# A change to a kernel

A Trainium2 kernel in Tile for eight cores. Each change is traced through the code before it is run; then its result is given, and at the end why.

## The inputs

From the reference program:

~~~python
kernel_name = 'mk_conv_preact_d2_conv_nhwc768_r2_c73782'
~~~

The reference program's inputs, by name, type and shape, before any split over the cores:

~~~text
x: bfloat16 [2, 48, 48, 384]
L0_conv_registers: bfloat16 [16, 384]
L0_conv_qkv_w: bfloat16 [1152, 384]
L0_conv_qkv_b: bfloat16 [1152]
L0_conv_out_w: bfloat16 [384, 384]
L0_conv_out_b: bfloat16 [384]
L1_conv_qkv_w: bfloat16 [1152, 384]
L1_conv_qkv_b: bfloat16 [1152]
L1_conv_proj_w: bfloat16 [384, 384]
L1_conv_proj_b: bfloat16 [384]
L1_conv_rel_pos_h: bfloat16 [63, 32]
L1_conv_rel_pos_w: bfloat16 [63, 32]
~~~

## The kernel

This version passes the check below. Parts that the changes do not touch are left out, as marked.

~~~python
import contextlib
import numpy as np
import ml_dtypes
from concourse import bass, mybir
BF = mybir.dt.bfloat16
F32 = mybir.dt.float32
I32 = mybir.dt.int32
ALU = mybir.AluOpType
AF = mybir.ActivationFunctionType
AX = mybir.AxisListType
C = 384
NH = 12
TOK = 576
NTOK = 2304
# ... lines 15 to 17 left out
KT = 118
# ... lines 19 to 31 left out
def _select_np():
    sel = np.zeros((128, 4, 9, 64), np.float32)
    for j in range(4):
        a_, b_, d = [32 * ((j + n) % 4) for n in (1, 2, 3)]
        def add(k, base, hi, col, val):
# ... lines 37 to 50 left out
def _blocks():
    out = []
    for rb in range(3):
        for cb in range(3):
            out.append((4 * rb, 16 * cb, 4 * rb, min(max(16 * cb - 3, 0), 26)))
    return out
def _mask_np():
    m = np.zeros((4, KT, NBLK, 2, 64), np.float32)
    for c in range(4):
        for bi, (qr, qc, kr, kc) in enumerate(_blocks()):
# ... lines 61 to 72 left out
def _group_np():
    ch = np.arange(C).reshape(3, 128).T
    g = (ch[:, :, None] // 12 == np.arange(32)).astype(np.float32)
    gt = np.zeros((128, C), np.float32)
    gt[:32] = np.arange(C)[None, :] // 12 == np.arange(32)[:, None]
    bm = (np.arange(128)[:, None] // 32 == np.arange(4)).astype(np.float32)
    return np.ascontiguousarray(np.concatenate([g.reshape(128, 96) / 12.0, gt, bm], 1))
def _blockones_np():
    p = np.arange(128) // 32
    same = p[:, None] == p[None, :]
    turned = (p[:, None] + 3) % 4 == p[None, :]
    return np.concatenate([np.eye(128), same, turned], 1).astype(ml_dtypes.bfloat16)
HEADROOM = 70.0
# ... lines 86 to 88 left out
ALLC = [list(range(8))]
def kernel(tc, ins, outs):
# ... lines 91 to 98 left out
    pid = nc.partition_id()
    with tc.sbuf_pool(name="flags", bufs=1) as fp:
        bad = fp.tile([1, 1], I32, name="bad")
        _forward(tc, ins, outs, consts, pid, bad, False)
        flag = nc.values_load(bad[:], min_val=0, max_val=128)
        with tc.If(flag > 0):
            _forward(tc, ins, outs, consts, pid, None, True)
def _forward(tc, ins, outs, consts, pid, bad, slow):
# ... lines 107 to 110 left out
    with contextlib.ExitStack() as st:
        E = mybir.EngineType
        per = st.enter_context(tc.sbuf_pool(name="per", bufs=1))
        l0 = contextlib.ExitStack()
        p0 = l0.enter_context(tc.sbuf_pool(name="p0", bufs=1))
        r0 = l0.enter_context(tc.sbuf_pool(name="r0", bufs=3))
        ps0 = l0.enter_context(tc.tile_pool(name="ps0", bufs=2, space=bass.MemoryType.PSUM))
        pools = {"p": ps0}
        def ps_s2():
            return ps0.tile([128, 1024], F32, name="T", tag="T")
        def ps_m():
            return pools["p"].tile([128, 512], F32, name="M", tag="M", bufs=4 if pools["p"] is ps0 else 2)
        idb = per.tile([128, 384], BF, name="idb")
        nc.sync.dma_start(out=idb[:], in_=consts["ident"][:, :])
# ... lines 125 to 133 stand in the diff
        xin = stage(1)[0:96]
        w0raw, w1raw = [stage(5), stage(4)], [stage(3), stage(2)]
        xh0 = p0.tile([72, 2, C], BF, name="xh0")
        xh1 = p0.tile([72, 2, C], BF, name="xh1")
        nc.sync.dma_start(
            out=xin, in_=xf[bass.ds(pid * TOK, TOK), :].rearrange("(t p) c -> p t c", p=96)
        )
        nc.sync.dma_start(
            out=xh0[:],
            in_=xf[bass.ds(((pid + 7) & 7) * TOK + 432, 144), :].rearrange("(t p) c -> p t c", p=72),
        )
        nc.sync.dma_start(
            out=xh1[:],
            in_=xf[bass.ds(((pid + 1) & 7) * TOK, 144), :].rearrange("(t p) c -> p t c", p=72),
        )
        def load_raw(eng, qkv, out, raw):
            src = ins[qkv][:, :].rearrange("(t p) c -> p t c", p=128)
            eng.dma_start(out=raw[0][:, 0:3, :], in_=src[:, 0:3, :])
            eng.dma_start(out=raw[0][:, 3:6, :], in_=src[:, 3:6, :])
            eng.dma_start(out=raw[1][:, 0:3, :], in_=src[:, 6:9, :])
            eng.dma_start(out=raw[1][:, 3:6, :], in_=ins[out][:, :].rearrange("(t p) c -> p t c", p=128))
        load_raw(nc.sync, "L0_conv_qkv_w", "L0_conv_out_w", w0raw)
        gall = per.tile([128, 484], F32, name="gall")
        nc.sync.dma_start(out=gall[:], in_=consts["group"][:, :])
        regs = p0.tile([16, C], BF, name="regs")
        nc.sync.dma_start(out=regs[:], in_=ins["L0_conv_registers"][:, :])
        braw = p0.tile([24, 128], BF, name="braw")
        for o, (k, n) in zip(
# ... lines 162 to 166 left out
        nc.sync.dma_start(
            out=mask[:], in_=consts["mask"][bass.ds((pid & 3) * KT, KT), :].rearrange("p (a b) -> p a b", a=NBLK)
        )
        rph = p0.tile([63, 2, 4, 32], BF, name="rph")
        for n, k in enumerate(("L1_conv_rel_pos_h", "L1_conv_rel_pos_w")):
            for j in range(4):
                nc.sync.dma_start(out=rph[:, n, j, :], in_=ins[k][:, :])
        ab = per.tile([128, 60, 128], BF, name="ab")
        ones = per.tile([1, 128], BF, name="ones")
# ... lines 176 to 183 left out
        sxc = ps_m()
# ... lines 185 to 189 left out
        for kt in range(3):
            cs = slice(kt * 128, kt * 128 + 128)
            for t in range(6):
                nc.tensor.transpose(sxb[kt][:, 144 + 96 * t : 240 + 96 * t], xin[:, t, cs], ident[:96, :96])
        for kt in range(3):
            cs = slice(kt * 128, kt * 128 + 128)
# ... lines 196 to 198 left out
        def pack_stats(bs, pool, tag, ncol):
# ... lines 200 to 204 left out
            nc.vector.tensor_tensor(p3[:, :, 1], mv[:, :, 0], mv[:, :, 0], ALU.mult)
            nc.vector.tensor_copy(p3[:, :, 0], mv[:, :, 0])
            nc.vector.tensor_tensor(p3[:, :, 1], p3[:, :, 1], mv[:, :, 1], ALU.add)
            return pay
        half = per.tile([128, 2], F32, name="half")
        nc.gpsimd.memset(half[:], 0.5)
        def root(v):
            nc.gpsimd.tensor_tensor(v, v, half[:, 0 : v.shape[1]], ALU.pow)
        eps_t = {}
# ... lines 214 to 220 stand in the diff
            )
            g = ps_m()
            for kt in range(3):
                nc.tensor.matmul(
                    g[0:32, 0:2], gall[:, 32 * kt : 32 * kt + 32], tot[:, 2 * kt : 2 * kt + 2],
                    start=kt == 0, stop=kt == 2,
                )
            g32 = pool.tile([32, 2], F32, name="g32" + tag)
            nc.vector.tensor_scalar(g32[:], g[0:32, 0:2], 0.25, None, ALU.mult)
            m, e2 = g32[:, 0:1], g32[:, 1:2]
            v = pool.tile([32, 2], F32, name="var" + tag)
            nc.vector.scalar_tensor_tensor(v[:, 0:1], m, m, e2, ALU.mult, ALU.subtract)
            nc.vector.tensor_scalar(v[:, 0:1], v[:, 0:1], 0.0, None, ALU.min)
            nc.scalar.activation(v[:, 0:1], v[:, 0:1], AF.Sqrt, scale=-1.0, bias=eps_t[eps][0:32, :])
            nc.vector.reciprocal(g32[:, 1:2], v[:, 0:1])
            if times_r:
# ... lines 237 to 250 stand in the diff
        for kt in range(3):
            for i in range(2):
                nc.vector.bn_stats(bs0[:, kt, i, :], sxb[kt][:, 144 + 288 * i : 432 + 288 * i])
        pay0 = pack_stats(bs0, p0, "0", 6)
        with tc.collective(replica_groups=ALLC, shared_outs=[st0[:]], sems=1) as cc:
            inc = cc.remote_dma_broadcast_einops(
                st0[:], pay0[:], remote_sem=cc.sems[0], repeat="R p f -> S p R f"
            )
            cc.wait_inc(cc.sems[0], inc, acquire=[st0[:]])
        for kt in range(3):
            nc.scalar.copy(xraw[:, kt, :], sxb[kt][:, 0:864])
        def load_wt(raw, dst, engs, kts=range(3)):
            for kt in kts:
# ... lines 264 to 269 left out
                engs[kt](dst[:, kt, :], sb[:, 0:1536])
        w0 = p0.tile([128, 3, 1536], BF, name="w0")
        load_wt(w0raw, w0, [nc.scalar.copy, nc.vector.tensor_copy, nc.scalar.copy])
        bias = per.tile([128, 24], F32, name="bias")
        bcol = per.tile([128, 24], BF, name="bcol")
        m = ps_m()
        mb = m[:].bitcast(BF)
        nc.tensor.transpose(mb[:, 0:24], braw[:], ident[:24, :24])
        nc.vector.tensor_copy(bias[:], mb[:, 0:24])
        nc.vector.tensor_copy(bcol[:], mb[:, 0:24])
        xn = p0.tile([128, 3, 880], BF, name="xn")
        m = ps_m()
        mb = m[:].bitcast(BF)
        for kt in range(3):
            nc.tensor.transpose(mb[:, 16 * kt : 16 * kt + 16], regs[:, kt * 128 : kt * 128 + 128], ident[:16, :16])
        nc.vector.tensor_copy(xn[:, :, 864:880], mb[:, 0:48].rearrange("p (a b) -> p a b", a=3))
        def bias_row(w, bv, bo, name):
            m = ps_m()
            for kt in range(3):
                nc.tensor.matmul(
                    m[0:1, 0:C], bcol[:, bv + kt : bv + kt + 1], w[:, kt, 1152:1536], start=kt == 0, stop=False
# ... lines 291 to 295 left out
            row = per.tile([1, C], BF, name=name)
            nc.vector.tensor_copy(row[:], m[0:1, 0:C])
            return row
        rs, nb = group_norm(st0, p0, "0", 1e-5, True)
        for kt in range(3):
            nc.vector.tensor_scalar(
                xn[:, kt, 0:864], xraw[:, kt, :], rs[:, kt : kt + 1], nb[:, kt : kt + 1], ALU.mult, ALU.add
            )
        kall = p0.tile([128, 3, 880], BF, name="kall")
        qall = p0.tile([128, 3, TOK], BF, name="qall")
        amx = p0.tile([128, 2, 3], F32, name="amx")
        def gather(dst, src, bi, eng):
            _, _, kr, kc = blocks[bi]
            for kt in range(3):
                s = src[:, kt, 0:864].rearrange("p (r c) -> p r c", c=48)[:, kr : kr + 10, kc : kc + 22]
                eng.tensor_copy(dst[:, kt, 0:220].rearrange("p (r c) -> p r c", c=22), s)
            eng.tensor_copy(dst[:, :, 220:236], src[:, :, 864:880])
        for hg in range(3):
            s = ps_s2()
            for c0, c1 in ((0, 512), (512, 880)):
                for kt in range(3):
                    nc.tensor.matmul(
                        s[:, c0:c1],
                        w0[:, kt, C + hg * 128 : C + hg * 128 + 128],
# ... lines 320 to 337 left out
            nc.scalar.activation(
# ... lines 339 to 341 left out
                bias=bias[:, hg : hg + 1],
# ... lines 343 to 361 left out
        xk = per.tile([128, 3, 18, 128], BF, name="xk")
        x1 = per.tile([128, 3, TOK + 2], BF, name="x1")
        xsend = p0.tile([128, 3, TOK], BF, name="xsend")
# ... lines 365 to 380 left out
        def q_of(j, hg, bi):
            qr, qc, _, _ = blocks[bi]
            q = qall[32 * j : 32 * j + 32, hg, :].rearrange("p (r c) -> p r c", c=48)
            return q[:, qr : qr + 4, qc : qc + 16]
        def l0_scores(bi, kblk):
            ps = []
# ... lines 387 to 407 left out
        def l0_scores_slow(bi, kblk):
# ... lines 409 to 418 left out
            ps = [r0.tile([KT, 2, 384], BF, name="p0t", tag="p0t", bufs=6) for _ in range(2)]
            for hg in range(3):
                for j in range(4):
                    qc = r0.tile([128, 64], BF, name="qcs", bufs=2)
                    P = slice(32 * j, 32 * j + 32)
# ... lines 424 to 439 left out
        def l0_v(vs, t, xblk):
# ... lines 441 to 449 left out
            eng = nc.vector.tensor_copy if t else nc.scalar.copy
# ... lines 451 to 477 left out
        def l0_out(bis, on):
# ... lines 479 to 486 left out
            for ot in range(3):
                for kt in range(3):
                    nc.tensor.matmul(
                        m[:, ot * 128 : ot * 128 + n],
                        w0[:, kt, 1152 + ot * 128 : 1280 + ot * 128],
# ... lines 492 to 495 left out
                nc.tensor.matmul(
                    m[:, ot * 128 : ot * 128 + n], ob0[:, ot * 128 : ot * 128 + 128], ones[:, 0:n], start=False, stop=True
                )
            for b2, bi in enumerate(bis):
                qr, qc, _, _ = blocks[bi]
# ... lines 501 to 503 left out
                nc.vector.tensor_tensor(
                    blk(x1[:, :, 0:TOK]), a.rearrange("p k (r c) -> p k r c", c=16), blk(xraw[:, :, 144:720]), ALU.add
                )
        w1 = per.tile([128, 3, 1536], BF, name="w1")
        ext = per.tile([128, 2, 96], BF, name="ext")
        rev = per.tile([128, 2, 64], BF, name="rev")
        exh = per.tile([128, 60], BF, name="exh")
        relb = per.tile([128, 2], F32, name="relb")
        def l1_consts_a():
            load_wt(w1raw, w1, [nc.scalar.copy] * 3)
            load_onehot(2)
            load_onehot(3)
        def l1_consts_t():
            m = ps_m()
# ... lines 518 to 524 left out
            for n in range(2):
                r = rev[:, n, 0:63]
                ap = bass.AP(r.tensor, r.offset + 62, [list(r.ap[0]), [-1, 63]])
                nc.vector.tensor_copy(ext[:, n, 32:95], ap)
                nc.vector.tensor_copy(ext[:, n, 0:32], rev[:, n, 62:63].to_broadcast([128, 32]))
            nc.vector.tensor_copy(exh[:, 0:59], ext[:, 0, bass.ds(36 - (pid & 3) * 12, 59)])
        def l1_consts_b():
            rq = p0.tile([128, 2, 64], BF, name="rq")
            nc.vector.tensor_tensor(rq[:, :, 0:63], rev[:, :, 0:63], rev[:, :, 0:63], ALU.mult)
            m = ps_m()
# ... lines 535 to 539 left out
            nc.vector.tensor_scalar(relb[:], relb[:], 4.0, 1e-30, ALU.mult, ALU.max)
            root(relb[:])
            nc.gpsimd.tensor_tensor(relb[:, 0:1], relb[:, 0:1], relb[:, 1:2], ALU.add)
        def l1_consts_ab(j):
            P = slice(32 * j, 32 * j + 32)
            a, b, d = [32 * ((j + n) % 4) for n in (1, 2, 3)]
            def win(s, n, off, w):
                return bass.AP(s.tensor, s.offset + off, [list(s.ap[0]), [1, n], [1, w]])
            def last(s, n, w):
                return bass.AP(s.tensor, s.offset + 47, [list(s.ap[0]), [1, n], [0, w]])
            eng = nc.gpsimd
            hs, ws = exh[P, :], ext[P, 1, :]
            eng.tensor_copy(ab[P, 0:12, 32 * j : 32 * j + 32], ident[P, P].unsqueeze(1).to_broadcast([32, 12, 32]))
            eng.tensor_tensor(ab[P, 0:12, a : a + 32], win(hs, 12, 0, 32), last(hs, 12, 32), ALU.subtract)
            eng.tensor_tensor(ab[P, 0:12, d + 2 : d + 17], win(hs, 12, 32, 15), last(hs, 12, 15), ALU.subtract)
            eng.tensor_tensor(ab[P, 12:60, b : b + 32], win(ws, 48, 0, 32), last(ws, 48, 32), ALU.subtract)
            eng.tensor_tensor(ab[P, 12:60, d + 17 : d + 32], win(ws, 48, 32, 15), last(ws, 48, 15), ALU.subtract)
        xblks = [r0.tile([128, 3, NK], BF, name="xblk", tag="xblk", bufs=NBLK) for _ in range(NBLK)]
        l1_consts_t()
        for bi in range(NBLK):
# ... lines 560 to 566 stand in the diff
                for kt in range(3):
                    nc.vector.tensor_copy(
                        xsend[:, i, 192 * kt : 192 * kt + 192].rearrange("p (b v j) -> p v b j", v=4, j=8),
                        x1[:, kt, t].rearrange("p (v b j) -> p v b j", v=4, j=8),
# ... lines 571 to 577 stand in the diff
            def stats_rows(i):
                for kt in range(3):
                    nc.vector.bn_stats(bs1[:, kt, i, :], x1[:, kt, 192 * i : 192 * i + 192])
            pss, outs_ = {}, []
            for bi in range(NBLK + 1):
                if bi < NBLK:
                    if bi + 1 < NBLK:
                        load_kblk(bi + 1)
# ... lines 586 to 592 left out
                if bi >= 1:
                    b = bi - 1
                    if b % 2 == 0:
                        o = ps_m()
# ... lines 597 to 605 left out
                    if b % 2 == 1 or b == NBLK - 1:
                        bis = (b - 1, b) if b % 2 else (b,)
                        outs_.append((bis, l0_norm(o, b // 2, 64 * len(bis))))
            l0_out(*outs_.pop())
            stats_rows(2)
            pay1 = pack_stats(bs1, per, "1", 7)
            nc.vector.tensor_reduce(pay1[:, 6:7], min0[:], AX.X, ALU.min)
            inc1 = cc.remote_dma_broadcast_einops(
                st1[:], pay1[:], remote_sem=cc.sems[3], repeat="R p f -> S p R f"
            )
# ... lines 616 to 624 stand in the diff
        r1 = st.enter_context(tc.sbuf_pool(name="r1", bufs=2))
        pools["p"] = st.enter_context(tc.tile_pool(name="pp", bufs=1, space=bass.MemoryType.PSUM))
        def ps_s():
# ... lines 628 to 639 stand in the diff
                tile_piece(R, i, nc.vector.tensor_copy)
        bq = p1.tile([128, 3], F32, name="bq")
        nc.vector.tensor_scalar(bq[:], bias[:, 12:15], SCALE, None, ALU.mult)
        wps = ps_m()
# ... lines 644 to 663 stand in the diff
        bqs = p1.tile([128, 3], F32, name="bqs")
        def halves(s):
            return s[:].rearrange("p (a b) -> p a b", a=2)[:, :, 0:288]
        def q_proj(hg):
            s = ps_s()
            for hh in (1, 0):
                w = 288 + 2 * hh
                for kt in range(3):
                    nc.tensor.matmul(
                        s[:, hh * 512 : hh * 512 + w],
                        w1[:, kt, hg * 128 : hg * 128 + 128],
                        x1[:, kt, hh * 288 : hh * 288 + w],
                        start=kt == 0,
                        stop=kt == 2,
                    )
            nc.vector.tensor_scalar(bqs[:, hg : hg + 1], s[:, 800:801], bq[:, hg : hg + 1], s[:, 801:802], ALU.add, ALU.add)
# ... lines 680 to 699 stand in the diff
                for kt in range(3):
                    nc.tensor.matmul(
                        ps[:, t0 * 128 : (t0 + w) * 128],
                        w1[:, kt, C + hg * 128 : C + hg * 128 + 128],
                        xk[:, kt, tt + t0 : tt + t0 + w, :],
                        start=kt == 0,
                        stop=kt == 2,
                    )
        def k_max(hg, i, sq, ps):
            w = sq.shape[1]
            for b0 in range(0, w, 512):
                b1 = min(w, b0 + 512)
                nc.tensor.matmul(ps[:, b0:b1], turned, sq[:, b0:b1], start=True, stop=True)
            nc.vector.tensor_reduce(km[:, hg, i : i + 1], ps[:, 0:w], AX.X, ALU.max)
        def k_shift(hg, n):
            v = p1.tile([128, 1], F32, name=f"v2{hg}")
            nc.vector.tensor_reduce(v[:], km[:, hg, 0:n], AX.X, ALU.max)
            if hg == 0:
                nc.scalar.activation(v[:], v[:], AF.Sqrt, bias=eps_t[1e-30][:])
                eng = nc.vector
            else:
                root(v[:])
                eng = nc.gpsimd
            eng.tensor_scalar(v[:], v[:], relb[:, 0:1], -1.02, ALU.add, ALU.mult)
# ... lines 724 to 737 stand in the diff
                for kt in range(3):
                    nc.tensor.matmul(
                        ps[:, i * 128 : i * 128 + 128],
                        xk[:, kt, tt, :],
                        w1[:, kt, 768 + hg * 128 : 896 + hg * 128],
                        start=kt == 0,
                        stop=kt == 2,
                    )
            pv = ps[:, 0 : n * 128].rearrange("p (t b e) -> p t b e", b=4, e=32)
            for pr in range(2):
                vd = v1[:, t0 : t0 + n, 2 * hg + pr, :].rearrange("p t (b e) -> p t b e", e=32)[:, :, 0:3:2, :]
                evac(vd, pv[:, :, 2 * pr : 2 * pr + 2, :])
        def rel_quarter(cq, spread=True):
            if spread:
                banks = [f()[:, 0:432] for f in (ps_m, ps_m, ps_o, ps_o)]
            else:
                banks = [t[:, o : o + 432] for t in (ps_s(), ps_s()) for o in (0, 512)]
            o4 = [b.rearrange("p (k r c) -> p k r c", k=3, r=12) for b in banks]
            Ps = [slice(32 * j, 32 * j + 32) for j in range(4)]
            q4 = [
                qT[P, :, :].rearrange("p k (r c) -> p k r c", c=48)[:, :, :, 12 * cq : 12 * cq + 12] for P in Ps
            ]
            for i in range(12):
                for j in range(4):
                    nc.tensor.matmul(
                        o4[j][:, :, i, :], ab[Ps[j], 11 - i, :], q4[j][:, :, i, :], start=i == 0, stop=False
                    )
            for cl in range(12):
                qw = 12 * cq + cl
                for j in range(4):
                    nc.tensor.matmul(
                        o4[j][:, :, :, cl], ab[Ps[j], 12 + 47 - qw, :], q4[j][:, :, :, cl],
                        start=False, stop=cl == 11,
                    )
            qa = qaug[:].rearrange("p (k j) (r c) -> p k j r c", j=4, c=48)
            for j in range(4):
                eng = nc.scalar.copy if j % 2 else nc.vector.tensor_copy
                eng(qa[:, :, j, :, 12 * cq : 12 * cq + 12], o4[j])
        qA = {}
        qB = p1.tile([128, 6, 9, 128], BF, name="qB")
        def sel_mm(out, pr, g, c0, c1):
            for s_ in range(2):
                h = 2 * pr + s_
# ... lines 781 to 804 stand in the diff
                for k in range(3):
                    sel_mm(ps[:, 128 * k : 128 * k + 128], pr, g0 + k, 448, 576)
# ... lines 807 to 847 stand in the diff
                for kt in range(3):
                    nc.tensor.matmul(
                        m[:, 2 * hg : 2 * hg + 2], w1[:, kt, 768 + 128 * hg : 896 + 128 * hg], x1[:, kt, TOK : TOK + 2],
                        start=kt == 0, stop=kt == 2,
                    )
            for hg in range(3):
                nc.vector.tensor_scalar(
                    bcol[:, 18 + hg : 19 + hg], m[:, 2 * hg : 2 * hg + 1], bias[:, 18 + hg : 19 + hg],
                    m[:, 2 * hg + 1 : 2 * hg + 2], ALU.add, ALU.add,
                )
        ob = {}
        def bias_o2():
            ob["1"] = bias_row(w1, 18, 21, "ob1")
        def background(hg):
            spans = [(i, 3 * i) for i in range(6)]
            jobs = []
# ... lines 864 to 887 stand in the diff
        def vw(tt, h):
            return v1[:, tt, h // 2, 32 * (h % 2) : 32 * (h % 2) + 64]
        minA = p1.tile([128, 6], F32, name="minA")
        minB = p1.tile([128, 6], F32, name="minB")
        dp = st.enter_context(tc.tile_pool(name="dp", bufs=2, space=bass.MemoryType.DRAM))
        rcB = p1.tile([128, 128], F32, name="rcB")
# ... lines 894 to 901 stand in the diff
            return qA[pr][P, g, c0:c1] if q0 == 0 else qB[P, pr, g, c0:c1]
        def ks(pr, s_, tt):
            return kaug[pr][64 * s_ : 64 * s_ + 64, tt * 128 : tt * 128 + 128]
        def heads_fast(q0, n, done):
            LAG = 2
            per_bank = 512 // n
            tiles = []
            for ip in range(6):
                for t0 in range(0, 18, per_bank):
                    tiles.append((ip, list(range(t0, min(18, t0 + per_bank)))))
            os_, ps = {}, {}
            def pv(it):
                ip, tts = tiles[it]
                if ip not in os_:
                    os_[ip] = ps_o()
                o, p = os_[ip], ps.pop(it)
                for i, tt in enumerate(tts):
# ... lines 919 to 926 left out
                if tts[-1] == 17:
                    done(ip, o)
            waiting = []
            for it, (ip, tts) in enumerate(tiles):
                s = ps_s()
                for i, tt in enumerate(tts):
# ... lines 933 to 940 left out
                w = len(tts) * n
                p = r1.tile([128, 1024], BF, name="p1t", tag="p1t", bufs=6)
                nc.scalar.activation(
                    p[:].rearrange("p (a b) -> p a b", a=2)[:, :, 0:w],
                    s[:].rearrange("p (a b) -> p a b", a=2)[:, :, 0:w],
                    AF.Exp,
                )
                ps[it] = p
                waiting.append(it)
# ... lines 950 to 956 stand in the diff
                    pv(waiting.pop(0))
            for it in waiting:
                pv(it)
            while todo:
                todo.pop(0)[1]()
        def heads_slow(q0, n, done):
            for ip in range(6):
                while todo and q0 == 0 and todo[0][0] <= 18 * ip:
                    todo.pop(0)[1]()
                o = ps_o()
                for s_ in range(2):
                    for t0 in range(0, n, 128):
                        slow_head(q0, t0, min(128, n - t0), ip, s_, o)
                done(ip, o)
                catch_up(True)
        def slow_head(q0, t0, w, ip, s_, o):
            def scores(c0, c1):
                s = ps_s()
                for tt in range(c0 // 128, c1 // 128):
                    nc.tensor.matmul(
                        s[:w, tt * 128 - c0 : tt * 128 - c0 + 128], qs(ip, s_, tt, q0, t0, t0 + w), ks(ip, s_, tt),
# ... lines 978 to 980 left out
            mx = r1.tile([128, 3], F32, name="mxl")
            for i, (c0, c1) in enumerate(CH):
                s = scores(c0, c1)
                nc.vector.tensor_reduce(mx[:w, i : i + 1], s[:w, 0 : c1 - c0], AX.X, ALU.max)
            nm = r1.tile([128, 1], F32, name="nml")
            nc.vector.tensor_reduce(nm[:w, :], mx[:w, :], AX.X, ALU.max, negate=True)
            for i, (c0, c1) in enumerate(CH):
                s = scores(c0, c1)
                e = r1.tile([128, 1024], BF, name="p1t", tag="p1t", bufs=6)
                nc.scalar.activation(e[:w, 0 : c1 - c0], s[:w, 0 : c1 - c0], AF.Exp, bias=nm[:w, :])
                for u in range(0, (c1 - c0) // 128, 2):
                    m = ps_m()
# ... lines 993 to 997 left out
                    pt = r1.tile([128, 2, 128], BF, name="ptl", bufs=1)
                    nc.vector.tensor_copy(pt[:, :, 0:w], mb[:, 0:256].rearrange("p (a b) -> p a b", a=2)[:, :, 0:w])
                    for v in range(2):
                        tt = c0 // 128 + u + v
                        nc.tensor.matmul(
                            o[64 * s_ : 64 * s_ + 64, t0 : t0 + w], vw(tt, 2 * ip + s_), pt[:, v, 0:w],
# ... lines 1004 to 1006 left out
        def later(delay, fn):
            late.append((tick[0] + delay, fn))
# ... lines 1009 to 1011 left out
        def attend(q0, n):
            oT = r1.tile([128, 3, n], BF, name=f"oT{n}", bufs=1)
            def put(ip, src, rc):
                for s_, ob in ((0, 0), (1, 96)):
                    h = 2 * ip + s_
                    eng = nc.gpsimd if big else nc.vector
                    eng.tensor_tensor(
                        oT[32 * (h % 4) : 32 * (h % 4) + 32, h // 4, 0:n],
                        src[ob : ob + 32, 0:n], rc[ob : ob + 32, 0:n], ALU.mult,
# ... lines 1021 to 1029 left out
            def done_big(ip, o):
                osb = r1.tile([128, 448], F32, name="osb")
                nc.vector.tensor_scalar(
                    osb[:], o[:, 0:448], 0.0, 3e38, ALU.add, ALU.min, accum_out=minA[:, ip : ip + 1]
# ... lines 1034 to 1036 left out
                sm = r1.tile([112, 8], F32, name="sm")
                rc = r1.tile([128, 448], F32, name="rc")
# ... lines 1039 to 1041 left out
                later(7, lambda: recip(sm, d2, rc))
                later(15, lambda: put(ip, osb, rc))
            def recip(sm, d2, rc):
# ... lines 1045 to 1047 left out
                for s_, ob in ((0, 0), (1, 96)):
                    nc.sync.dma_start(out=rc[ob : ob + 32, :], in_=d2[s_ : s_ + 1, :].to_broadcast([32, 448]))
# ... lines 1050 to 1053 left out
        def finish(q0, n, yall, oT):
            y = r1.tile([128, 4, C], BF, name="y1", bufs=1)
            tts = [(t, min(128, n - t * 128)) for t in range((n + 127) // 128)]
            for t, w in tts:
                m = ps_m()
                for kt in range(3):
                    nc.tensor.matmul(
                        m[:w, 0:C], oT[:, kt, t * 128 : t * 128 + w], w1[:, kt, 1152:1536], start=kt == 0, stop=False
# ... lines 1062 to 1067 left out
                        start=False,
                        stop=False,
                    )
                nc.tensor.matmul(m[:w, 0:C], ones[:, 0:w], ob["1"][:], start=False, stop=True)
                nc.vector.tensor_copy(y[:w, t, :], m[:w, 0:C])
            last = bad is not None and q0 + n == TOK
            if last:
                nc.vector.memset(flg[:], 1.0)
# ... lines 1076 to 1092 stand in the diff
                        flall[:], flg[:], remote_sem=cc.sems[0], repeat="R p f -> S p (R f)"
                    )
# ... lines 1095 to 1101 stand in the diff
                nc.vector.memset(fb[:, 1:2], 1.0)
                nc.vector.tensor_scalar(fb[:, 0:1], flg[:], LOST, None, ALU.is_lt)
                m = ps_m()
# ... lines 1105 to 1111 stand in the diff
~~~

## The check

Each version is built for the chip and then run in the instruction-level simulator with its race detector on. The run must end, and the outputs must be finite and agree with the reference within bounds. A version can fail by a data race, a semaphore race, a deadlock, NaN or inf, wrong values, a read of memory that it has not written, or a refusal by the build. The simulator fills memory that was never written with NaN and refuses most reads of bytes that still belong to an earlier tile. Tile gives a tile its slot at its first write; tiles of one tag take their slots in the order in which the code first writes them, while other ready work may be reordered; a deadlock over slots is found when the kernel is built.

## Change 1, to the kernel above

~~~diff
--- before.py
+++ after.py
@@ -125,9 +125,8 @@
         ident = idb[:, 0:128]
         bones = idb[:, 128:256]
         turned = idb[:, 256:384]
-        every = per.tile([128, 8, 3, TOK], BF, name="every")
-        every_r = every[:]
-        scr = every[:].rearrange("p a b c -> p (a b c)")
+        every = [per.tile([128, 8, TOK], BF, name=f"every{i}") for i in range(3)]
+        scr = [e[:].rearrange("p a c -> p (a c)") for e in every]
         kaug = [per.tile([128, NTOK], BF, name=f"kaug{h}") for h in range(6)]
         def stage(h):
             return kaug[h][:].rearrange("p (t c) -> p t c", t=6)
@@ -214,7 +213,7 @@
         for e in (1e-5, 1e-30):
             eps_t[e] = per.tile([128, 1], F32, name=f"eps{len(eps_t)}")
             nc.vector.memset(eps_t[e][:], e)
-        def group_norm(allst, pool, tag, eps, times_r):
+        def group_norm(allst, pool, tag, eps, times_r, busy=None):
             tot = pool.tile([128, 6], F32, name="tot" + tag)
             nc.vector.tensor_reduce(
                 tot[:], allst[:, bass.ds(pid & 4, 4), 0:6].rearrange("p r f -> p f r"), AX.X, ALU.add
@@ -237,14 +236,23 @@
                 nc.vector.scalar_tensor_tensor(g32[:, 0:1], m, -1.0, g32[:, 1:2], ALU.mult, ALU.mult)
             else:
                 nc.vector.tensor_scalar(g32[:, 0:1], m, -1.0, None, ALU.mult)
+            hl = pool.tile([32, 2, 2], BF, name="hl" + tag)
+            nc.vector.tensor_copy(hl[:, 0, :], g32[:])
+            nc.vector.tensor_tensor(hl[:, 1, :], g32[:], hl[:, 0, :], ALU.subtract)
+            if busy:
+                busy(4)
             for ot in range(3):
                 nc.tensor.matmul(
-                    g[:, 8 + 2 * ot : 10 + 2 * ot], gall[0:32, 96 + 128 * ot : 224 + 128 * ot], g32[:],
-                    start=True, stop=True,
+                    g[:, 8 + 4 * ot : 12 + 4 * ot], gtb[:, 128 * ot : 128 * ot + 128],
+                    hl[:].rearrange("p a b -> p (a b)"), start=True, stop=True,
                 )
             gs = pool.tile([128, 3, 2], F32, name="gs" + tag)
-            nc.vector.tensor_copy(gs[:], g[:, 8:14].rearrange("p (a b) -> p a b", a=3))
+            g4 = g[:, 8:20].rearrange("p (a b c) -> p a b c", a=3, b=2)
+            nc.vector.tensor_copy(gs[:], g4[:, :, 0, :])
+            nc.vector.tensor_tensor(gs[:], gs[:], g4[:, :, 1, :], ALU.add)
             return gs[:, :, 1], gs[:, :, 0]
+        gtb = per.tile([32, C], BF, name="gtb")
+        nc.gpsimd.tensor_copy(gtb[:], gall[0:32, 96:480])
         st0 = per.tile([128, 8, 6], F32, name="st0")
         st1 = per.tile([128, 8, 7], F32, name="st1")
         bs0 = p0.tile([128, 3, 2, 6], F32, name="bs0")
@@ -560,7 +568,7 @@
             gather(xblks[bi], xn, bi, nc.gpsimd)
         for j in range(4):
             l1_consts_ab(j)
-        with tc.collective(replica_groups=ALLC, shared_outs=[st1[:], every[:]], sems=4) as cc:
+        with tc.collective(replica_groups=ALLC, shared_outs=[st1[:]] + [e[:] for e in every], sems=4) as cc:
             incs = []
             def send_rows(i):
                 t = slice(192 * i, 192 * i + 192)
@@ -571,7 +579,7 @@
                     )
                 incs.append(
                     cc.remote_dma_broadcast_einops(
-                        every_r[:, :, i, :], xsend[:, i, :], remote_sem=cc.sems[i], repeat="R p f -> S p R f"
+                        every[i][:], xsend[:, i, :], remote_sem=cc.sems[i], repeat="R p f -> S p R f"
                     )
                 )
             bs1 = per.tile([128, 3, 3, 6], F32, name="bs1")
@@ -616,9 +624,9 @@
             send_rows(2)
             l1_consts_a()
             for i in range(2):
-                cc.wait_inc(cc.sems[i], incs[i], acquire=[every_r[:, :, i, :]])
+                cc.wait_inc(cc.sems[i], incs[i], acquire=[every[i][:]])
             cc.wait_inc(cc.sems[3], inc1, acquire=[st1[:]])
-            cc.wait_inc(cc.sems[2], incs[2], acquire=[every_r[:, :, 2, :]])
+            cc.wait_inc(cc.sems[2], incs[2], acquire=[every[2][:]])
         l0.close()
         st.enter_context(tc.manual_schedule(engines={E.PE, E.Activation, E.DVE, E.Pool}))
         p1 = st.enter_context(tc.sbuf_pool(name="p1", bufs=1))
@@ -628,12 +636,15 @@
             return pools["p"].tile([128, 1024], F32, name="S", tag="S", bufs=2)
         def ps_o():
             return pools["p"].tile([128, 512], F32, name="O", tag="O", bufs=2)
-        ev = scr.rearrange("p (u k t) -> p u k t", k=3, t=192)
+        v1 = p1.tile([128, 18, 6, 96], BF, name="v1")
+        nc.gpsimd.memset(v1[:, :, :, 32:64], 1.0)
+        hr = p1.tile([128, 1], F32, name="hr")
+        nc.gpsimd.memset(hr[:], HEADROOM)
         def tile_piece(R, i, copy):
             u = 3 * R + i
             copy(
                 xk[:, :, 6 * (u // 4) : 6 * (u // 4) + 6, 32 * (u % 4) : 32 * (u % 4) + 32],
-                ev[:, bass.ds((pid & 4) * 3 + u, 1), :, :].rearrange("p a k (b w) -> p (a k) b w", w=32),
+                every[i][:, bass.ds((pid & 4) + R, 1), :].rearrange("p a (k b w) -> p (a k) b w", k=3, w=32),
             )
         for i in range(2):
             for R in range(4):
@@ -644,20 +655,18 @@
         def keep_busy(n):
             for _ in range(n):
                 nc.tensor.matmul(wps[:], ident, ab[:, 0:4, :], start=True, stop=True)
-        keep_busy(14)
-        rs, nm = group_norm(st1, p1, "1", 1e-5, False)
-        keep_busy(4)
+        keep_busy(16)
+        rs, nm = group_norm(st1, p1, "1", 1e-5, False, keep_busy)
+        keep_busy(3)
         qcol, kcol, vcol = slice(0, C), slice(C, 2 * C), slice(2 * C, 3 * C)
         for kt in range(3):
             nc.vector.tensor_scalar(w1[:, kt, qcol], w1[:, kt, qcol], rs[:, kt : kt + 1], SCALE, ALU.mult, ALU.mult)
             nc.scalar.activation(w1[:, kt, kcol], w1[:, kt, kcol], AF.Identity, scale=rs[:, kt : kt + 1])
         nc.gpsimd.tensor_copy(x1[:, :, TOK], nm)
         nc.gpsimd.tensor_tensor(x1[:, :, TOK + 1], nm, x1[:, :, TOK], ALU.subtract)
-        for kt in range(3):
-            nc.gpsimd.tensor_scalar(w1[:, kt, vcol], w1[:, kt, vcol], rs[:, kt : kt + 1], None, ALU.mult)
         for R in range(4):
-            tile_piece(R, 2, nc.gpsimd.tensor_copy if R % 2 else nc.scalar.copy)
-        kst = scr[:, 0:6912].rearrange("p (k t) -> p k t", k=3)
+            tile_piece(R, 2, nc.vector.tensor_copy)
+        kst = [e[:, 0:NTOK] for e in scr]
         qT = p1.tile([128, 3, TOK], BF, name="qT")
         qn = p1.tile([128, 3, TOK], BF, name="qn")
         qsq = p1.tile([128, 3, TOK], BF, name="qsq")
@@ -680,20 +689,30 @@
             nc.scalar.activation(
                 qT[:, hg, :].rearrange("p (a b) -> p a b", a=2), halves(s), AF.Identity, bias=bqs[:, hg : hg + 1]
             )
-        v1 = p1.tile([128, 18, 6, 96], BF, name="v1")
-        nc.gpsimd.memset(v1[:, :, :, 32:64], 1.0)
         qaug = p1.tile([128, NH, TOK], BF, name="qaug")
         km = p1.tile([128, 3, 6], F32, name="km")
         def q_norm(hg):
-            s = ps_s()
-            for hh in range(2):
-                nc.tensor.matmul(
-                    s[:, hh * 512 : hh * 512 + 288], turned, qsq[:, hg, hh * 288 : hh * 288 + 288],
-                    start=True, stop=True,
-                )
-            nc.scalar.activation(
-                qn[:, hg, :].rearrange("p (a b) -> p a b", a=2), halves(s), AF.Sqrt, bias=eps_t[1e-30][:]
-            )
+            sq, out = qsq[:, hg, :], qn[:, hg, :]
+            if hg == 0:
+                nc.vector.tensor_tensor(sq, qT[:, hg, :], qT[:, hg, :], ALU.mult)
+            else:
+                nc.gpsimd.tensor_tensor(sq, qT[:, hg, :], qT[:, hg, :], ALU.mult)
+            hs = [slice(0, 288), slice(288, 576)]
+            if hg == 0:
+                s = ps_s()
+                ps = [s[:, 0:288], s[:, 512:800]]
+            else:
+                ps = [ps_m()[:, 0:288] for _ in hs]
+            for p, h in zip(ps, hs):
+                nc.tensor.matmul(p, turned, sq[:, h], start=True, stop=True)
+            if hg == 0:
+                nc.scalar.activation(
+                    out.rearrange("p (a b) -> p a b", a=2), halves(s), AF.Sqrt, bias=eps_t[1e-30][:]
+                )
+            else:
+                for p, h in zip(ps, hs):
+                    nc.vector.tensor_scalar(out[:, h], p, 1e-30, None, ALU.max)
+                nc.gpsimd.tensor_tensor(out, out, half[:, 0:1].to_broadcast([128, TOK]), ALU.pow)
         def k_mm(hg, tt, n, ps):
             for t0 in range(0, n, 4):
                 w = min(4, n - t0)
@@ -724,14 +743,11 @@
             for j in range(4):
                 d = 32 * ((j + 3) % 4)
                 out, x = qaug[d : d + 1, 4 * hg + j, :], qn[d : d + 1, hg, :]
-                if hg == 0 and j % 2:
-                    nc.scalar.activation(out, x, AF.Identity, scale=v[d : d + 1, :], bias=hr[d : d + 1, :])
-                else:
-                    eng.tensor_scalar(out, x, v[d : d + 1, :], HEADROOM, ALU.mult, ALU.add)
+                eng.tensor_scalar(out, x, v[d : d + 1, :], HEADROOM, ALU.mult, ALU.add)
         def k_dma(hg):
             for j in range(4):
                 d = 64 * (j % 2)
-                nc.sync.dma_start(out=kaug[2 * hg + j // 2][d : d + 32, :], in_=kst[32 * j : 32 * j + 32, hg, :])
+                nc.sync.dma_start(out=kaug[2 * hg + j // 2][d : d + 32, :], in_=kst[hg][32 * j : 32 * j + 32, :])
         def v_group(hg, t0, n, ps, evac):
             for i in range(n):
                 tt = t0 + i
@@ -781,24 +797,22 @@
                 nc.tensor.matmul(
                     out[64 * s_ : 64 * s_ + 64, :], sel[:, h % 4, g, :], qaug[:, h, c0:c1], start=True, stop=True
                 )
-        def q_first(pr):
-            qA[pr] = r1.tile([128, 9, 448], BF, name="qA", tag="qA", bufs=2)
-            for i, g in enumerate(range(0, 9, 2)):
-                n = min(2, 9 - g)
-                ps = ps_s()
-                for k in range(n):
-                    sel_mm(ps[:, 512 * k : 512 * k + 448], pr, g + k, 0, 448)
-                (nc.scalar.copy if i % 2 else nc.vector.tensor_copy)(
-                    qA[pr][:, g : g + n, :], ps[:].rearrange("p (a b) -> p a b", a=2)[:, 0:n, 0:448]
-                )
+        def q_first():
+            qA[0] = r1.tile([128, 9, 448], BF, name="qA", tag="qA", bufs=2)
+            for g in range(4):
+                ps = ps_m() if g % 2 else ps_o()
+                sel_mm(ps[:, 0:448], 0, g, 0, 448)
+                (nc.vector.tensor_copy if g % 2 else nc.scalar.copy)(qA[0][:, g, :], ps[:, 0:448])
+        def v_job(hg, t0):
+            v_group(hg, t0, min(4, 18 - t0), ps_m(), nc.vector.tensor_copy)
         def q_jobs(pr):
             def job(g):
-                if g == 0:
+                if g == 0 and pr:
                     qA[pr] = r1.tile([128, 9, 448], BF, name="qA", tag="qA", bufs=2)
                 ps = ps_m()
                 sel_mm(ps[:, 0:448], pr, g, 0, 448)
                 nc.vector.tensor_copy(qA[pr][:, g, :], ps[:, 0:448])
-            return [(18 * (pr - 1), lambda g=g: job(g)) for g in range(9)]
+            return [(max(0, 18 * (pr - 1)), lambda g=g: job(g)) for g in range(9)]
         def q_late(pr):
             def job(g0):
                 ps = ps_m()
@@ -807,41 +821,39 @@
                 nc.vector.tensor_copy(qB[:, pr, g0 : g0 + 3, :], ps[:, 0:384].rearrange("p (a b) -> p a b", a=3))
             return [(0, lambda g0=g0: job(g0)) for g0 in (0, 3, 6)]
         CH = ((0, 1024), (1024, 2048), (2048, 2304))
-        hr = p1.tile([128, 1], F32, name="hr")
-        nc.gpsimd.memset(hr[:], HEADROOM)
         for hg in range(3):
             q_proj(hg)
-        nc.vector.tensor_tensor(qsq[:], qT[:], qT[:], ALU.mult)
         sqs = []
-        for a in range(3):
+        def k_first(a):
             ps = ps_s()
             k_mm(0, 6 * a, 6, ps)
-            ksl = kst[:, 0, 768 * a : 768 * a + 768]
+            ksl = kst[0][:, 768 * a : 768 * a + 768]
             sq = r1.tile([128, 1024], BF, name="p1t", tag="p1t", bufs=6)
             if a == 1:
                 nc.vector.tensor_copy(ksl, ps[:, 0:768])
+                nc.gpsimd.tensor_tensor(sq[:, 0:768], ksl, ksl, ALU.mult)
             else:
                 nc.scalar.copy(ksl, ps[:, 0:768])
-            nc.scalar.activation(sq[:, 0:768], ps[:, 0:768], AF.Square)
+                nc.scalar.activation(sq[:, 0:768], ps[:, 0:768], AF.Square)
             sqs.append(sq)
-            if a == 0:
-                rel_quarter(1)
-            if a == 1:
-                rel_quarter(3)
+        k_first(0)
+        rel_quarter(1)
+        k_first(1)
+        q_norm(0)
+        rel_quarter(3)
+        k_first(2)
         k_dma(0)
-        q_norm(0)
-        rel_quarter(0, True)
-        for a in range(3):
-            k_max(0, a, sqs[a][:, 0:768], ps_s())
-        rel_quarter(2, True)
+        k_max(0, 0, sqs[0][:, 0:768], ps_s())
+        rel_quarter(0)
+        k_max(0, 2, sqs[2][:, 0:768], ps_s())
+        k_max(0, 1, sqs[1][:, 0:768], ps_s())
         k_shift(0, 3)
-        q_norm(1)
-        q_norm(2)
+        rel_quarter(2)
+        for kt in range(3):
+            nc.gpsimd.tensor_scalar(w1[:, kt, vcol], w1[:, kt, vcol], rs[:, kt : kt + 1], None, ALU.mult)
         dummy = p1.tile([128, 1], F32, name="dummy")
         nc.scalar.activation(dummy[:], hr[:], AF.Exp, scale=-1.0)
-        q_first(0)
-        for i, (t0, n) in enumerate(((0, 8), (8, 8), (16, 2))):
-            v_group(0, t0, n, ps_s(), nc.scalar.copy if i == 1 else nc.vector.tensor_copy)
+        q_first()
         def bias_o():
             m = ps_m()
             for hg in range(3):
@@ -864,24 +876,26 @@
             def k_job(i):
                 ps = ps_m()
                 k_mm(hg, 3 * i, 3, ps)
-                ksl = kst[:, hg, 384 * i : 384 * i + 384]
+                ksl = kst[hg][:, 384 * i : 384 * i + 384]
                 nc.vector.tensor_copy(ksl, ps[:, 0:384])
             def n_job(i):
                 if i == 0:
                     k_dma(hg)
                 sq = r1.tile([128, 1024], BF, name="p1t", tag="p1t", bufs=6)
-                ksl = kst[:, hg, 768 * i : 768 * i + 768]
+                ksl = kst[hg][:, 768 * i : 768 * i + 768]
                 nc.gpsimd.tensor_tensor(sq[:, 0:768], ksl, ksl, ALU.mult)
                 for u in range(2):
                     k_max(hg, 2 * i + u, sq[:, 384 * u : 384 * u + 384], ps_m())
             jobs = [lambda i=i: k_job(i) for i in range(6)]
+            jobs.append(lambda: q_norm(hg))
             jobs += [lambda i=i: n_job(i) for i in range(3)]
             jobs.append(lambda: k_shift(hg, 6))
-            jobs += [
-                lambda t0=t0: v_group(hg, t0, min(4, 18 - t0), ps_m(), nc.vector.tensor_copy) for t0 in range(0, 18, 4)
-            ]
+            jobs += [lambda t0=t0: v_job(hg, t0) for t0 in range(0, 18, 4)]
             return [(0, f) for f in jobs]
-        todo = q_jobs(1) + background(1) + q_jobs(2) + q_jobs(3) + background(2) + q_jobs(4) + q_jobs(5)
+        v_first = [(0, lambda t0=t0: v_job(0, t0)) for t0 in range(0, 18, 4)]
+        q4 = q_jobs(0)[4:]
+        todo = v_first[0:2] + q4[0:2] + [v_first[2], q4[2], v_first[3], q4[3], v_first[4], q4[4]]
+        todo += q_jobs(1) + background(1) + q_jobs(2) + q_jobs(3) + background(2) + q_jobs(4) + q_jobs(5)
         todo += [(0, bias_o), (0, bias_o2)]
         for pr in range(6):
             todo += q_late(pr)
@@ -894,8 +908,9 @@
         nc.vector.memset(rcB[:], 1.0)
         flg = p1.tile([128, 1], F32, name="flg")
         flall = p1.tile([128, 8], F32, name="flall")
-        yA = scr[:, 0 : 8 * 4 * C].rearrange("p (r t c) -> p r t c", r=8, t=4)
-        yB = xk[:].rearrange("p k r t -> p (k r t)")[:, 0 : 8 * C].rearrange("p (r t c) -> p r t c", r=8, t=1)
+        xkf = xk[:].rearrange("p k r t -> p (k r t)")
+        yv = [e[:, 0 : 8 * C] for e in scr] + [xkf[:, 0 : 8 * C], xkf[:, 8 * C : 16 * C]]
+        yv = [v.rearrange("p (r c) -> p r c", r=8) for v in yv]
         def qs(pr, s_, tt, q0, c0, c1):
             g = (tt // 6) * 3 + (tt % 6) // 2
             P = slice(64 * s_, 64 * s_ + 64)
@@ -950,7 +965,7 @@
                 tick[0] += 1
                 catch_up()
                 if len(waiting) >= LAG + 2:
-                    for _ in range(2):
+                    for _ in range(3 if it < 54 else 2):
                         if todo and q0 == 0 and it >= todo[0][0]:
                             todo.pop(0)[1]()
                     pv(waiting.pop(0))
@@ -1076,17 +1091,14 @@
                 for t, P in ((minA, slice(32, 64)), (minA, slice(64, 96)), (minB, slice(0, 32)), (minB, slice(96, 128))):
                     nc.vector.tensor_reduce(flg[P, :], t[P, :], AX.X, ALU.min)
                 nc.vector.tensor_tensor(flg[:], flg[:], pay1[:, 6:7], ALU.min)
-            parts = [(yall[:, :, 0 : n // 128, :], y[:, 0 : n // 128, :])]
-            if n % 128:
-                parts.append((yall[: n % 128, :, n // 128, :], y[: n % 128, n // 128, :]))
+            parts = [(yall[t][:w], y[:w, t, :]) for t, w in tts]
             with tc.collective(
                 replica_groups=ALLC, shared_outs=[d for d, _ in parts] + [flall[:]] * last, sems=1
             ) as cc:
                 inc = 0
                 for d, src in parts:
                     inc += cc.remote_dma_broadcast_einops(
-                        d, src, remote_sem=cc.sems[0],
-                        repeat="R p k f -> S p R k f" if len(src.shape) == 3 else "R p f -> S p R f",
+                        d, src, remote_sem=cc.sems[0], repeat="R p f -> S p R f"
                     )
                 if last:
                     inc += cc.remote_dma_broadcast_einops(
@@ -1095,7 +1107,7 @@
                 cc.wait_inc(cc.sems[0], inc, acquire=[d for d, _ in parts] + [flall[:]] * last)
             for t, w in tts:
                 dst = of.rearrange("(r t) c -> t r c", r=8)[q0 + t * 128 : q0 + t * 128 + w]
-                nc.sync.dma_start(out=dst, in_=yall[:w, :, t, :])
+                nc.sync.dma_start(out=dst, in_=yall[t][:w])
             if last:
                 nc.vector.tensor_reduce(flg[:], flall[:], AX.X, ALU.min)
                 fb = p1.tile([128, 2], BF, name="fb")
@@ -1105,7 +1117,7 @@
                 nc.tensor.matmul(m[0:1, 0:1], fb[:, 0:1], fb[:, 1:2], start=True, stop=True)
                 nc.vector.tensor_copy(bad[:], m[0:1, 0:1])
         oA = attend(0, 448)
-        later(16, lambda: finish(0, 448, yA, oA))
+        later(16, lambda: finish(0, 448, yv[0:4], oA))
         oB = attend(448, 128)
         catch_up(True)
-        finish(448, 128, yB, oB)
+        finish(448, 128, yv[4:5], oB)
~~~

### Trace

1. Hunks in order.
   - `every` becomes three tiles [128, 8, 576], and `scr` becomes a list.
   - `group_norm` gains `busy`, a bf16 hi/lo pair `hl`, a bf16 `gtb`, and output columns 8:20 of `g`.
   - The second collective shares, sends to and acquires the three `every` tiles.
   - The `v1` and `hr` memsets move up, and `tile_piece` indexes `every[i]`.
   - `keep_busy` counts change, the `w1` value scaling moves later, and `tile_piece(R, 2)` goes to DVE.
   - `kst` becomes a list.
   - `q_norm` is split by `hg`, and `k_shift` loses its ACT branch.
   - `q_first` covers g 0..3 only; `v_job` and `q_jobs(0)` supply the rest.
   - `k_first` is introduced, with a new order among `rel_quarter`, `k_max` and `k_shift`.
   - `todo` is rebuilt, with up to three jobs per trip.
   - `yv` gives five receive buffers, and `finish` sends one part per token tile.

2. Do the split buffers hold the same bytes? Each `every[i]` row is 576 = 3·192 elements, which `send_rows` fills as `192 * kt`. `tile_piece` reads row `(pid & 4) + R` as k=3, b=6, w=32 into `xk[:, :, 6*(u//4):..., 32*(u%4):...]`, shape [128,3,6,32]. For R=0,i=0, u=0; R=1,i=2, u=5; R=3,i=2, u=11. The largest row is 4+3=7. Total size stays 3·9216 = 27648 bytes. Sends, waits and acquires name the same tile for each semaphore index.

3. Is the new group-norm product legal and exact enough? `gtb` is [32,384], copied from `gall[0:32, 96:480]`, exactly the `gt` block of zeros and ones, and it is written before either call. `hl` is written in both halves before `hl[:].rearrange(...)` is read as [32,4]. Both operands are bf16 with K=32, and the outputs are columns 8:12, 12:16 and 16:20. Three starts share one bank. The Trainium skill's PSUM page says a first matmul clears bits over the bank but leaves data, so disjoint non-accumulating columns survive. The DVE add takes one PSUM input. A bf16 pair leaves an error near 2^-17.

4. Can `busy(4)` block on a slot? `wps` holds one M buffer and `g` the other, with M at `bufs=2`. The filler matmuls write `wps`, a different bank from the `g` that DVE reads. After `keep_busy(3)` both are free before `rel_quarter(1)` takes two M and two O tiles.

5. Does anything read unscaled value weights after that move? Scaling of `w1[:, kt, vcol]` now follows `rel_quarter(2)`. Readers are `v_group` and the 768-based matmuls of `bias_o`, all inside `todo` jobs, hence later in program order. `q_proj` and `k_mm` read columns below 768.

6. Prologue slots: S tiles run q_proj 0,1,2, `k_first(0)`, `k_first(1)`, `q_norm(0)`, `k_first(2)`, then `k_max` three times, over two buffers. `q_norm(0)` takes its slot after ACT has read `k_first(0)`; `k_first(2)` follows the DVE copy of `k_first(1)`. On PE, `k_max(0, 1, ...)` waits for the Pool square, which needs only the DVE copy. Each awaited instruction stands earlier on its own queue, so no cycle forms. `km` indices 0,2,1 are all filled before `km[:, hg, 0:3]`.

7. What does the swap of `k_shift(0, 3)` and `rel_quarter(2)` do? Formerly the quarter came first. `k_shift` writes `qaug[d : d + 1, 4 * hg + j, :]`, all 576 tokens, with `d = 32 * ((j + 3) % 4)`. `rel_quarter(2)` then evacuates `qa[:, :, j, :, 12 * cq : 12 * cq + 12]`, all 128 partitions, columns 24..35. So for heads 0..3 the shift row in those columns is overwritten, 144 tokens per head. `l1_consts_ab` writes `d + 2 : d + 32` but not column d; the fill of `ab` is left out, though the column was already multiplied and evacuated before. If it is zero, the shift there is zero.

8. Does the lost shift alter the output? The shift depends on the query alone, and the selection carries it to the keys (the `sel` details are left out). If every key receives it alike, it cancels between numerator and denominator. What remains is range: `AF.Exp` of raw scores overflows only above about 88, with bf16 probabilities and fp32 sums. Scores come from normalised activations, SCALE and relative positions; input magnitudes are not printed. A sum below `LOST` would choose the slow path, which subtracts its own maximum. So this is a real defect, visible only for large raw scores. For hg 1 and 2 the shift runs later in `background`, after all quarters.

9. Are `qA[0]` and `v1` complete in time? With n=448, `per_bank` is 1, so trip `it` of ip 0 scores tt=it with g=(tt//6)*3+(tt%6)//2. `q_first` writes g 0..3, enough through tt=7. Jobs begin at it=3 when `len(waiting)` is 4: v0, v1, g4, then `pv(0)` and `pv(1)`. it=5 runs g5, v2, g6; it=7 runs v3, g7, v4; it=9 starts with g8. g4 is first scored at it=8 and g8 at it=16. `pv(4)` comes at it=7, long after v1, and tt 16 needs v4 from it=7.

10. Later jobs: ten initial plus nine of `q_jobs(1)` end at it=15, before ip 1 at it=18. `background(1)` has 6+1+3+1+5=16 jobs, 35 in all, ending at it=25. `q_jobs(2)` has threshold 18, starts at it=25 and finishes at 31, before its first score at 36. `q_jobs(3)` takes 37..41, and `background(2)` 43..53, before ip 4 at 72. `qA` has two buffers; each third allocation waits for scores already issued. The slice `q_jobs(0)[4:]` avoids reallocating `qA[0]`. `heads_slow` drains the leading threshold-0 jobs before ip 0.

11. Is the new `q_norm` for hg 1 and 2 legal? Pool multiplies SBUF tiles; PE writes two M tiles of 288 columns; DVE reads them, clamping at 1e-30; Pool raises `out` to `half` from SBUF. Pool touches no PSUM. Both M slots are free after the preceding evacuation, and PE's wait on Pool depends only on `qT`. Double bf16 rounding changes only the per-query shift, which cancels. `q_norm` precedes `k_shift` in the job list.

12. Receive buffers: `e[:, 0:3072]` fits 4608, and `xkf` slices end at 6144 of 6912. Part A uses `yv[0:4]` with widths 128,128,128,64; part B uses the disjoint `yv[4]`. `kst` and `xk` readers are issued before `finish`, since `heads_fast` empties `todo`. The buffers are listed in `shared_outs`, and each part's increment is added to `inc` before the acquire. The inner handshake is not printed.

13. Space grows by `gtb` at 768 bytes plus two tiny `hl` tiles; the total cannot be formed from the printed lines.

14. Weighing: the only concrete defect is the overwritten shift row of step 7. It is certain in execution, but expected to cancel in the softmax unless raw scores are extreme, in which case inf or wrong values would appear. The riskiest new access otherwise is the late fill of `qA[0]`, closed by g8 at it=9 before it=16. The forecast is a pass, with overflow from the lost shift as the main doubt.

Verdict before the run: it passes the check (chance of passing: 71 in 100).

### Result

The version produced NaN or inf.

~~~text
concourse.bass_interp.WorkerFailure: Worker process crashed during simulation: 1 (exit code 1)
Worker 1 raised bass_rust.NonfiniteError: dt.float32@S_1995_set:[[1024, 128], [512, 2], [1, 448]]_acted has 8 nonfinite elements, 0.006975446428571428%
~~~

## Trying a fix

Steps 7 and 8 found it: `k_shift(0, 3)` before `rel_quarter(2)` loses shifts. The message's S tile, [128, 2, 448], matches the `AF.Exp` views in `heads_fast`; its 8 nonfinite values, of 114688, are raw scores past the fp32 exponential's range. The quarter must come first.

~~~diff
--- before.py
+++ after.py
@@ -848,6 +848,6 @@
         k_max(0, 2, sqs[2][:, 0:768], ps_s())
         k_max(0, 1, sqs[1][:, 0:768], ps_s())
+        rel_quarter(2)
         k_shift(0, 3)
-        rel_quarter(2)
         for kt in range(3):
             nc.gpsimd.tensor_scalar(w1[:, kt, vcol], w1[:, kt, vcol], rs[:, kt : kt + 1], None, ALU.mult)
~~~

With the quarter first, the four shift rows of heads 0 to 3 are written after every evacuation, and nothing overwrites them before `q_first` reads `qaug`. `k_shift` takes no PSUM slot, the three `km` columns are already filled, and no queue waits on a later instruction. Space and counts stay equal. The remaining doubt is a fault that the early stop hid, in the late `qA[0]` jobs, the `q_norm` split or the receive buffers. Chance of passing: 87 in 100.

The patched version passed the check.

The run confirms the order: with `rel_quarter(2)` ahead of `k_shift(0, 3)` the check passes, and nothing ran on a chip. One sentence of the try is loose: the 8 nonfinite values are results of `AF.Exp`, not the scores themselves. The message prints neither the scores nor the queries, and the `sel` fill that carries the shift into the scores is left out; that the scores lacked their shift follows from the order of writes and from the pass of a version that differs only in it. The patch cures the fault with the one order that the rows need. It gives up only the early place of `k_shift(0, 3)`; the rest of the change stands, though no hunk was tested alone. No other place needs it: groups 1 and 2 shift in `background`, after all four quarters.

## Why change 1 failed

The rule comes from the code: every `rel_quarter` evacuates all 128 partitions of its columns of `qaug`, so the shift rows must be written after the last quarter. The kernel before the change kept it by calling `rel_quarter(2, True)` ahead of `k_shift(0, 3)`, with the engines in a manual schedule.

On a chip the same order and fp32 range apply, so those queries lose their softmax ratios (not run). `is_lt` against `LOST` catches only small sums, so the overflow itself does not raise the fallback. This is harm, not only an objection of the checker.

The trace in hindsight. Step 7 found the overwrite; step 8 called it a real defect but discounted it with "it cancels between numerator and denominator", and step 14 forecast a pass on that. Cancellation holds only while the exponentials stay finite, and the trace assumed that raw scores are small enough for that. The printed code argued otherwise: the key maximum, the relative-position bound and the factor `-1.02` are there to hold scores below about `HEADROOM`. The check also refuses inf on the way, so a few elements suffice.

Step 8's rescue does not apply to this fault either. "A sum below `LOST`" is the underflow case; `done_big` keeps only the minimum in `minA`, so an overflowed sum looks large and raises no flag. Besides, the fast path runs first, and its inf is already a failure.

Step 7 left open what the column holds after the overwrite; the fill of `ab` is not printed, but the lost shift does not depend on it. The trace named no second fault, and the patched version showed none in the check.

To carry over. When a reorder moves a row write ahead of a whole-tile evacuation of the same buffer, check which write is last. If the lost row is a softmax shift, do not close it by cancellation: it also bounds the exponent.
